# A change to a kernel

A Trainium2 kernel in raw Bass. Each change is traced through the code before it is run; then its result is given, and at the end why.

## The inputs

From the reference program:

~~~python
kernel_name = 'mk_adj_preln_d1_adj_r2_df2ebb'
_drawn_inputs = setup_inputs
def setup_inputs(seed: int=0):
    np.random.seed(seed)
    _w = jnp.asarray
    def _rec_inputs():
        import jax
        import jax.numpy as jnp
        _gk = jax.random.key(seed)
        x = -0.0001538 + 1 * jax.random.normal(jax.random.fold_in(_gk, 1), (32, 256, 384), jnp.float32)
        _a = jax.random.bernoulli(jax.random.fold_in(_gk, 2), 0.0625, (32, 256, 256))
        _a = jnp.logical_or(_a, jnp.eye(256, dtype=bool))
        adj = _a
        return (x, adj)
    x, adj = _rec_inputs()
    def _L0_gnn_setup():
        import jax, jax.numpy as jnp
        import numpy as np
        B, S, H = (4, 1024, 384)
        NUM_HEADS = 6
        HEAD_SIZE = H // NUM_HEADS
        NEG = -9000000000000000.0
        def _heads(x):
            b, s, _ = x.shape
            return x.reshape(b, s, NUM_HEADS, HEAD_SIZE).transpose(0, 2, 1, 3)
        key = jax.random.key(seed)
        ks = jax.random.split(key, 10)
        seq_inputs = jax.random.normal(ks[0], (B, S, H), dtype=jnp.float32)
        gm = jax.random.randint(ks[1], (B, S, S), 0, 2) > 0
        graph_mask = gm | jnp.eye(S, dtype=bool)[None]
        sc = 1.0 / np.sqrt(H)
        Wq = jax.random.normal(ks[2], (H, H), dtype=jnp.float32) * sc
        bq = jnp.zeros((H,), dtype=jnp.float32)
        Wk = jax.random.normal(ks[3], (H, H), dtype=jnp.float32) * sc
        bk = jnp.zeros((H,), dtype=jnp.float32)
        Wv = jax.random.normal(ks[4], (H, H), dtype=jnp.float32) * sc
        bv = jnp.zeros((H,), dtype=jnp.float32)
        Wf = jax.random.normal(ks[5], (H, H), dtype=jnp.float32) * sc
        bf = jnp.zeros((H,), dtype=jnp.float32)
        return {'seq_inputs': seq_inputs, 'Wq': Wq, 'bq': bq, 'Wk': Wk, 'bk': bk, 'Wv': Wv, 'bv': bv, 'Wf': Wf, 'bf': bf, 'graph_mask': graph_mask}
    _L0_gnn_all = _L0_gnn_setup()
    _L0_gnn_in = {k: v for k, v in _L0_gnn_all.items() if k in ('Wq', 'bq', 'Wk', 'bk', 'Wv', 'bv', 'Wf', 'bf')}
    del _L0_gnn_all
    return {'x': x, 'adj': adj, 'L0_gnn_Wq': _L0_gnn_in['Wq'], 'L0_gnn_bq': _L0_gnn_in['bq'], 'L0_gnn_Wk': _L0_gnn_in['Wk'], 'L0_gnn_bk': _L0_gnn_in['bk'], 'L0_gnn_Wv': _L0_gnn_in['Wv'], 'L0_gnn_bv': _L0_gnn_in['bv'], 'L0_gnn_Wf': _L0_gnn_in['Wf'], 'L0_gnn_bf': _L0_gnn_in['bf']}
def setup_inputs(seed=0):
    import zlib
    import numpy as np
    out = dict(_drawn_inputs(seed))
    spreads = {'L0_gnn_bq': (0.0, 0.8),
     'L0_gnn_bk': (0.0, 0.8),
     'L0_gnn_bv': (0.0, 0.1),
     'L0_gnn_bf': (0.0, 0.1)}
    factors = {}
    for name, (base, spread) in spreads.items():
        noise = np.random.default_rng([zlib.crc32(name.encode()), seed]).standard_normal(out[name].shape)
        drawn = base * np.exp(spread * noise) if base else spread * noise
        out[name] = jnp.asarray(drawn.astype(out[name].dtype))
    for name, factor in factors.items():
        out[name] = (out[name] * factor).astype(out[name].dtype)
    return out
~~~

## The kernel

This version passes the check below. Parts that the changes do not touch are left out, as marked.

~~~python
# ... lines 1 to 3 stand in the diff
F32 = mybir.dt.float32
F16 = mybir.dt.float16
I32 = mybir.dt.int32
ALU = mybir.AluOpType
ACT = mybir.ActivationFunctionType
AX_X = mybir.AxisListType.X
ALL_MAX = bass.bass_isa.ReduceOp.max
P = 128
HEADS = 6
EPS = 1e-5
# ... lines 14 to 25 stand in the diff
    C = H // P
# ... lines 27 to 32 stand in the diff
        def sb(name, shape, dt):
            return ctx.enter_context(nc.sbuf_tensor(name, shape, dt))
        def bank(name):
            return ctx.enter_context(nc.psum_tensor(name, [P, 512], F32))
        def sem(name):
            return ctx.enter_context(nc.semaphore(name))
        w_raw = sb("w_raw", [P, 4, C, H], F32)
        w_hi = sb("w_hi", [P, 4, C, H], F16)
        w_lo = sb("w_lo", [P, 4, C, H], F16)
# ... lines 42 to 47 left out
        bf_full = sb("bf_full", [P, H], F32)
        zeros = sb("zeros", [P, P], F32)
        ident = sb("ident", [P, P], F32)
# ... lines 51 to 62 left out
        logit_product = sb("logit_product", [P, 2], F32)
# ... lines 64 to 72 stand in the diff
        var_s = sb("var_s", [P, QT], F32)
# ... lines 74 to 111 stand in the diff
        pool_const = sem("pool_const")
# ... lines 113 to 118 left out
        w_lo_ready = sem("w_lo_ready")
# ... lines 120 to 123 left out
        moments = sem("moments")
# ... lines 125 to 128 left out
        residual_ready = sem("residual_ready")
# ... lines 130 to 133 left out
        qk32_ready = sem("qk32_ready")
        qk_hi_ready = sem("qk_hi_ready")
        qk_lo_ready = sem("qk_lo_ready")
        v_ready = sem("v_ready")
        v_hi_ready = sem("v_hi_ready")
        v_lo_ready = sem("v_lo_ready")
# ... lines 140 to 148 stand in the diff
        ct_ready = sem("ct_ready")
        ct_hi_ready = sem("ct_hi_ready")
        ct_lo_ready = sem("ct_lo_ready")
        out_ready = sem("out_ready")
# ... lines 153 to 176 stand in the diff
            return f_scale[:, 0:1] if n == 3 else qkv_scale[:, n:n + 1]
# ... lines 178 to 189 stand in the diff
        out_v = out.rearrange("b (t p) h -> b t p h", p=P)
        block = ctx.enter_context(nc.Block())
# ... lines 192 to 212 stand in the diff
                sp.dma_start(dst, src.rearrange("(c p) -> p c", p=P),
                             allow_slow_non_contiguous=True).then_inc(small_in, 16)
            load_x(Batch(0, 0))
# ... lines 216 to 220 left out
            sp.dma_start(bf_row[:], bf.rearrange("(a n) -> a n", a=1)).then_inc(small_in, 16)
# ... lines 222 to 245 stand in the diff
        @block.gpsimd
        def _(pool):
            def normalise(b):
                wait(pool, var_ready, b.count(2, 2))
                pool.tensor_tensor(rstd[:], var_s[:], half[:], ALU.pow).then_inc(rstd_ready, 1)
                pool.wait_ge(rstd_ready, b.count(1, 1))
# ... lines 252 to 261 stand in the diff
                    pool.tensor_scalar(mask[b.parity][:, t], adj_in[b.parity][:, t], -1.0,
                                       mask_scale[:, 0:1], ALU.add, ALU.mult).then_inc(mask_ready, 1)
            def split_lo(b, j):
                wait(pool, qk_hi_ready, b.count(C, j + 1))
# ... lines 266 to 276 stand in the diff
            pool.wait_ge(pool_const, 3)
            pool.affine_select(out=ident[:], in_=ident[:], compare_op=ALU.not_equal, fill=1.0, base=0,
                               pattern=[[-1, P]], channel_multiplier=1).then_inc(pool_const, 1)
            normalise(Batch(0, 0))
            pool.wait_ge(peak_ready, 6)
# ... lines 282 to 319 stand in the diff
                for n in range(2):
                    act.activation(qk32[j][:, n], R_QK[j][:, n * S:(n + 1) * S], ACT.Identity,
                                   bias=qk_bias_s[:, n, j:j + 1], scale=qkv_ratio[:, n:n + 1])\
                       .then_inc(qk32_ready, 1)
            def v_hi_part(b, t):
                wait(act, v_ready, b.count(2, t + 1))
                act.activation(v_hi[b.parity][:, t, :, 0:D], R_V[t][:, 0:H].rearrange("p (h d) -> p h d", d=D),
                               ACT.Copy, scale=qkv_ratio[:, 2:3]).then_inc(v_hi_ready, 1)
            def context_hi(b, t):
                wait(act, ct_ready, b.count(2, t + 1))
                act.activation(ct_hi[t][:].rearrange("p c q -> p (c q)"), R_CT[t][:, 0:H],
                               ACT.Copy).then_inc(ct_hi_ready, 1)
            def weights_hi(n, cols=slice(0, H)):
                act.activation(w_hi[:, n, :, cols], w_raw[:, n, :, cols], ACT.Copy,
                               scale=w_scale(n)).then_inc(w_hi_ready, 1)
            act.wait_ge(dve_chain, 1)
            act.wait_ge(small_in, 64)
            for c in range(C):
                act.activation(bv_wide[:, c], zeros[:], ACT.Identity,
                               bias=bv_col[:, c:c + 1]).then_inc(wide_ready, 1)
            h_hi_part(Batch(0, 0))
# ... lines 341 to 346 left out
            act.wait_ge(factors_ready, 2)
# ... lines 348 to 398 stand in the diff
# ... lines 399 to 404 left out
            def mask_and_max(b, u):
                t, j = u // C, u % C
# ... lines 407 to 430 stand in the diff
                dve.tensor_copy(split[j][:, 1:3], qk32[j][:]).then_inc(qk_hi_ready, 1)
            def v_lo_part(b, t):
                wait(dve, v_hi_ready, b.count(2, t + 1))
                dve.scalar_tensor_tensor(
                    out=v_lo[b.parity][:, t], in0=R_V[t][:, 0:H].rearrange("p (h d) -> p h d", d=D),
                    scalar=qkv_ratio[:, 2:3], in1=v_hi[b.parity][:, t, :, 0:D],
                    op0=ALU.mult, op1=ALU.subtract).then_inc(v_lo_ready, 1)
            def divide(b, t):
                wait(dve, ctx_ready, b.count(UNITS, C * (t + 1)))
                dve.reciprocal(inv_sum[t][:], ctx_ps[:, :, D]).then_inc(inv_ready, 1)
                dve.wait_ge(inv_ready, b.count(2, t + 1))
                dve.tensor_tensor(context[t][:], ctx_ps[:, :, 0:D],
                                  inv_sum[t][:].unsqueeze(2).to_broadcast([P, HEADS, D]),
                                  ALU.mult).then_inc(context_ready, 1)
            def context_lo(b, t):
                wait(dve, ct_hi_ready, b.count(2, t + 1))
                dve.tensor_tensor(ct_lo[t][:].rearrange("p c q -> p (c q)"), R_CT[t][:, 0:H],
                                  ct_hi[t][:].rearrange("p c q -> p (c q)"),
                                  ALU.subtract).then_inc(ct_lo_ready, 1)
            def finish(b, t):
                wait(dve, out_ready, b.count(2, t + 1))
# ... lines 452 to 463 stand in the diff
                    dve.bn_aggr(out=mean_var[:, t], in_=stats[:, t]).then_inc(moments, 1)
                dve.wait_ge(moments, b.count(4, 4))
                wait(dve, norm_ready, b.count(2, 0))
                dve.tensor_scalar(var_s[:], mean_var[:, :, 1], EPS, H_SCALE ** -2, ALU.add,
                                  ALU.mult).then_inc(var_ready, 1)
                dve.tensor_scalar(neg_mean[:], mean_var[:, :, 0], -1.0, None,
                                  ALU.mult).then_inc(var_ready, 1)
# ... lines 471 to 480 left out
            def weights_lo(n, nth, cols=slice(0, H)):
                dve.wait_ge(w_hi_ready, nth)
                dve.scalar_tensor_tensor(
                    out=w_lo[:, n, :, cols], in0=w_raw[:, n, :, cols], scalar=w_scale(n),
                    in1=w_hi[:, n, :, cols], op0=ALU.mult, op1=ALU.subtract).then_inc(w_lo_ready, 1)
            for t in range(QT):
# ... lines 487 to 489 left out
            for p in range(2):
                dve.memset(v_hi[p][:, :, :, D:V1], 1.0).then_inc(ones_ready, 1)
# ... lines 492 to 498 stand in the diff
# ... lines 499 to 502 left out
            h_lo_part(Batch(0, 0))
            dve.wait_ge(peaks_joined, 1)
            step(dve.tensor_scalar(qkv_bound[:, 0:3], qkv_peak_all[:, 0:3], LEAST, None, ALU.max),
                 dve.scalar_tensor_tensor(out=qkv_bound[:, 3:6], in0=qkv_peak_all[:, 0:3], scalar=float(H),
                                          in1=qkv_peak_all[:, 3:6], op0=ALU.mult, op1=ALU.add))
# ... lines 508 to 512 left out
            step(dve.scalar_tensor_tensor(out=qkv_ratio[:], in0=qkv_scale[:, 3:6], scalar=1.0 / H_SCALE,
# ... lines 514 to 517 left out
                 dve.tensor_scalar(qk_bias_s[:, 1], qk_bias[:, 1], qkv_scale[:, 4:5], None, ALU.mult))
            dve.tensor_scalar(logit_unscale[:], logit_product[:, 0:1], -1.0 / D ** 0.5, None,
                              ALU.mult).then_inc(factors_ready, 1)
            dve.tensor_scalar(mask_scale[:], logit_product[:, 1:2], -NEG * D ** 0.5, None,
                              ALU.mult).then_inc(factors_ready, 1)
            dve.wait_ge(factors_ready, 2)
            def scale_output():
# ... lines 525 to 527 left out
                step(dve.tensor_tensor(out_unscale[:], qkv_unscale[:, 5:6], f_unscale[:], ALU.mult))
# ... lines 529 to 604 stand in the diff
            def three(out_ap, a_hi, a_lo, m_hi, m_lo, first, last):
                pe.matmul(out_ap, a_hi, m_hi, start=first, stop=False)
                pe.matmul(out_ap, a_hi, m_lo, start=False, stop=False)
                return pe.matmul(out_ap, a_lo, m_hi, start=False, stop=last)
            def transpose_h(b):
# ... lines 610 to 616 stand in the diff
                            mm = pe.transpose(dst[:, o:o + P], normed[:, t, c * P:(c + 1) * P], ident[:])
                    mm.then_inc(ht_ready, 1)
# ... lines 619 to 651 stand in the diff
                    wait(pe, heads_placed[j], b.count(4 * 16, 4 * 16))
                wait(pe, logits_ready, b.count(2 * UNITS, 2 * u - 2))
                for a in range(2):
                    h = heads[b.parity][:, 2 * j + a]
                    q = h[:, 0, t * P:(t + 1) * P]
                    o = score_bank[u % 2][:, a * S:(a + 1) * S]
# ... lines 658 to 675 stand in the diff
                    wait(pe, context_ready, b.count(2, t))
# ... lines 677 to 683 stand in the diff
                        mm = pe.matmul(ctx_ps[:, h], lo, vh, start=False, stop=(s == QT - 1))
# ... lines 685 to 700 stand in the diff
                mm.then_inc(out_ready, 1)
            pe.wait_ge(dve_chain, 1)
            for _ in range(WARM_UPS):
                pe.matmul(ring[2][:, 0:P], zeros[:], zeros[:], start=True, stop=True)
            pe.wait_ge(pool_const, 4)
            transpose_h(Batch(0, 0))
            pe.wait_ge(small_in, 64)
            pe.matmul(ctx_bank[:, 0:H], ones_row[:], bf_row[:], start=True, stop=False)
            pe.wait_ge(wide_ready, C)
            pe.wait_ge(w_in[3], 16)
            for c in range(C):
                mm = pe.matmul(ctx_bank[:, 0:H], bv_wide[:, c], w_raw[:, 3, c], start=False, stop=(c == C - 1))
            mm.then_inc(bias_ps_ready, 1)
# ... lines 714 to 783 stand in the diff
        'L0_gnn_Wf', 'L0_gnn_bf']
def kernel(**inputs):
    import numpy as _np
    import concourse.bacc as _bacc
    from concourse import mybir as _mybir
    from concourse.bass_utils import run_bass_kernel_spmd as _run
# ... lines 790 to 799 left out
~~~

## The check

Each version is built for the chip and then run in the instruction-level simulator with its race detector on. The run must end, and the outputs must be finite and agree with the reference within bounds. A version can fail by a data race, a semaphore race, a deadlock, NaN or inf, wrong values, a read of memory that it has not written, or a refusal by the build. The simulator fills memory that was never written with NaN and refuses most reads of bytes that still belong to an earlier tile. The race detector takes semaphore waits and drains, with what follows from them, as order. Queue order serves between TensorE's matmuls and transposes, except in the row-tile case below; on another engine it does not order a compute instruction's write after an earlier compute instruction's read, whatever the distance. It also counts as data races, when nothing orders them, two engines on one PSUM bank and 32-partition quadrant, reads included; two matmuls from different row tiles of one tiling mode into one bank and quadrant; and two Pool instructions in which different Q7 cores both read or both write the same 16 partitions, the cores being counted from each operand's start partition. A wait on an engine's compute instruction covers its earlier compute instructions. Most reads of SBUF or PSUM bytes last written under another tensor's name are refused, padding included.

## Change 1, to the kernel above

~~~diff
--- before.py
+++ after.py
@@ -1,3 +1,4 @@
+import math
 from contextlib import ExitStack
 import concourse.bass as bass
 from concourse import mybir
@@ -14,12 +15,14 @@
 NEG = -9000000000000000.0
 H_SCALE = 2.0 ** 10
 P_SCALE = 2.0 ** 14
+P_RAISE = math.log(P_SCALE)
 TOP = 2.0 ** 14
 LEAST = 2.0 ** -60
 LEAST_QK = 2.0 ** -10
 EXPONENT = 0x7F800000
 WARM_UPS = 22
 FAR = 3.0e38
+RING = 4
 def gnn_attention(nc, x, adj, Wq, bq, Wk, bk, Wv, bv, Wf, bf, out):
     B, S, H = x.shape
     D = H // HEADS
@@ -27,6 +30,7 @@
     QT = S // P
     V1 = D + 1
     UNITS = QT * C
+    LAG = 4
     assert D * 2 == P and QT == 2 and C == 3 and B % 2 == 0
     ctx = ExitStack()
     with ctx:
@@ -64,9 +68,9 @@
         logit_unscale = sb("logit_unscale", [P, 1], F32)
         mask_scale = sb("mask_scale", [P, 1], F32)
         out_unscale = sb("out_unscale", [P, 1], F32)
-        x_in = [sb(f"x_in{p}", [P, QT, H], F32) for p in range(2)]
+        x_in = [sb(f"x_in{p}", [P, QT, H], F32) for p in range(RING)]
         adj_in = [sb(f"adj_in{p}", [P, QT, S], adj.dtype) for p in range(2)]
-        residual = [sb(f"residual{p}", [P, QT, H], F32) for p in range(2)]
+        residual = [sb(f"residual{p}", [P, QT, H], F32) for p in range(RING)]
         mask = [sb(f"mask{p}", [P, QT, S], F32) for p in range(2)]
         stats = sb("stats", [P, QT, 6], F32)
         mean_var = sb("mean_var", [P, QT, 2], F32)
@@ -74,38 +78,39 @@
         neg_mean = sb("neg_mean", [P, QT], F32)
         rstd = sb("rstd", [P, QT], F32)
         normed = sb("normed", [P, QT, H], F32)
-        h_hi = sb("h_hi", [P, C, S], F16)
-        h_lo = sb("h_lo", [P, C, S], F16)
+        h_hi = [sb(f"h_hi{p}", [P, C, S], F16) for p in range(2)]
+        h_lo = [sb(f"h_lo{p}", [P, C, S], F16) for p in range(2)]
         qk32 = [sb(f"qk32_{j}", [P, 2, S], F32) for j in range(C)]
         split = [sb(f"split{j}", [P, 4, S], F16) for j in range(C)]
         heads = [sb(f"heads{p}", [P, HEADS, 3, S], F16) for p in range(2)]
         v_hi = [sb(f"v_hi{p}", [P, QT, HEADS, V1], F16) for p in range(2)]
         v_lo = [sb(f"v_lo{p}", [P, QT, HEADS, D], F16) for p in range(2)]
-        logits = [sb(f"logits{u}", [P, 2, S], F32) for u in range(2)]
-        least = [sb(f"least{u}", [P, 2], F32) for u in range(2)]
-        probs = [sb(f"probs{u}", [P, 2, S], F32) for u in range(2)]
-        pt_hi = [sb(f"pt_hi{u}", [P, 2, QT, P], F16) for u in range(2)]
-        pt_lo = [sb(f"pt_lo{u}", [P, 2, QT, P], F16) for u in range(2)]
+        logits = [sb(f"logits{u}", [P, 2, S], F32) for u in range(3)]
+        least = [sb(f"least{u}", [P, 2], F32) for u in range(3)]
+        raised = [sb(f"raised{u}", [P, 2], F32) for u in range(3)]
+        probs = [sb(f"probs{u}", [P, 2, S], F32) for u in range(3)]
+        p_rows = [sb(f"p_rows{u}", [P, 2, 2, S], F16) for u in range(UNITS)]
+        p_cols = [sb(f"p_cols{u}", [P, 2, 2, QT, P], F16) for u in range(UNITS)]
         inv_sum = [sb(f"inv_sum{t}", [P, HEADS], F32) for t in range(QT)]
         context = [sb(f"context{t}", [P, HEADS, D], F32) for t in range(QT)]
         ct_hi = [sb(f"ct_hi{t}", [P, C, P], F16) for t in range(QT)]
         ct_lo = [sb(f"ct_lo{t}", [P, C, P], F16) for t in range(QT)]
         result = [sb(f"result{t}", [P, H], F32) for t in range(QT)]
         score_bank = [bank("scores0"), bank("scores1")]
-        pt_bank = [bank("probs_t0"), bank("probs_t1")]
         ctx_bank = bank("ctx")
-        ring = [bank("ring0"), bank("ring1"), bank("ring2")]
+        ring = [bank(f"ring{n}") for n in range(5)]
         R_HT = ring[0:2]
-        R_QK = [ring[0], ring[1], ring[1]]
-        R_V = ring[0:2]
-        R_CT = [ring[2], ring[2]]
-        R_OUT = [ring[2], ring[0]]
+        R_QK = [ring[0], ring[3], ring[2]]
+        R_V = [ring[3], ring[2]]
+        R_CT = [ring[1], ring[4]]
+        R_OUT = [ring[1], ring[4]]
         ctx_ps = ctx_bank[:, 0:HEADS * V1].rearrange("p (h d) -> p h d", h=HEADS)
         w_in = [sem(f"w_in{n}") for n in range(4)]
         small_in = sem("small_in")
-        x_loaded = [sem(f"x_loaded{p}") for p in range(2)]
+        x_loaded = [sem(f"x_loaded{p}") for p in range(RING)]
         adj_loaded = [sem(f"adj_loaded{p}") for p in range(2)]
         heads_placed = [sem(f"heads_placed{j}") for j in range(C)]
+        p_placed = [sem(f"p_placed{u}") for u in range(UNITS)]
         out_stored = [sem(f"out_stored{t}") for t in range(QT)]
         zeros_placed = sem("zeros_placed")
         dve_chain = sem("dve_chain")
@@ -140,9 +145,9 @@
         scores_ready = sem("scores_ready")
         logits_ready = sem("logits_ready")
         probs_ready = sem("probs_ready")
-        pt_ready = sem("pt_ready")
-        pt_hi_ready = sem("pt_hi_ready")
-        pt_lo_ready = sem("pt_lo_ready")
+        raised_ready = sem("raised_ready")
+        p_hi_ready = sem("p_hi_ready")
+        p_lo_ready = sem("p_lo_ready")
         ctx_ready = sem("ctx_ready")
         inv_ready = sem("inv_ready")
         context_ready = sem("context_ready")
@@ -153,24 +158,24 @@
         result_ready = sem("result_ready")
         class Batch:
             def __init__(self, i, k):
-                self.i, self.k, self.parity = i, k, k % 2
+                self.i, self.k, self.parity, self.slot = i, k, k % 2, k % RING
             def __add__(self, n):
                 return Batch(self.i, self.k + n)
             def exists(self):
                 return not isinstance(self.i, int) or 0 <= self.k < B
             def index(self):
-                return self.i * 2 + self.k
+                return self.i * RING + self.k
             def count(self, per, extra=0):
                 assert isinstance(self.i, int) or self.k * per + extra > 0
-                return self.i * (2 * per) + (self.k * per + extra)
-            def dma_count(self, per=1):
-                return self.i * (16 * per) + (self.k // 2 + 1) * 16 * per
+                return self.i * (RING * per) + (self.k * per + extra)
+            def dma_count(self, buffers):
+                return self.i * (16 * RING // buffers) + (self.k // buffers + 1) * 16
         def wait(eng, s, value):
             if not isinstance(value, int) or value > 0:
                 eng.wait_ge(s, value)
-        PAIRS_BEFORE_LOOP = 1
-        TURNS = (B - 4) // 2
-        assert PAIRS_BEFORE_LOOP == 1 and TURNS > 0
+        FIRST_IN_LOOP = 3
+        TURNS = (B - 8) // RING
+        assert B % RING == 0 and TURNS > 0
         def pair(j):
             return slice(j * P, (j + 1) * P)
         def w_scale(n):
@@ -178,12 +183,12 @@
         def alone(eng):
             eng.sem_inc(passed, 1)
         def cycles(eng, cycle):
-            for k in (-1, 0):
+            for k in range(-1, FIRST_IN_LOOP):
                 cycle(Batch(0, k))
             with eng.Fori(0, TURNS) as i:
-                cycle(Batch(i, 1))
-                cycle(Batch(i, 2))
-            for k in range(2 * TURNS + 1, B + 1):
+                for n in range(RING):
+                    cycle(Batch(i, FIRST_IN_LOOP + n))
+            for k in range(FIRST_IN_LOOP + RING * TURNS, B + 2):
                 cycle(Batch(0, k))
         x_v = x.rearrange("b (t p) h -> b p t h", p=P)
         adj_v = adj.rearrange("b (t p) k -> b p t k", p=P)
@@ -192,21 +197,28 @@
         @block.sync
         def _(sp):
             def load_x(b):
-                sp.dma_start(x_in[b.parity][:], x_v[b.index()]).then_inc(x_loaded[b.parity], 16)
+                sp.dma_start(x_in[b.slot][:], x_v[b.index()]).then_inc(x_loaded[b.slot], 16)
             def load_adj(b):
                 sp.dma_start(adj_in[b.parity][:], adj_v[b.index()]).then_inc(adj_loaded[b.parity], 16)
             def store(b, t):
                 wait(sp, result_ready, b.count(2, t + 1))
+                alone(sp)
                 sp.dma_start(out_v[b.index(), t], result[t][:]).then_inc(out_stored[t], 16)
             def place_heads(b, j):
                 wait(sp, qk_hi_ready, b.count(C, j + 1))
                 wait(sp, qk_lo_ready, b.count(C, j + 1))
+                alone(sp)
                 for a in range(2):
                     own = slice(D * a, D * a + D)
                     other = slice(D - D * a, 2 * D - D * a)
                     dst, src = heads[b.parity][:, 2 * j + a], split[j]
                     sp.dma_start(dst[own], src[own, 1:4]).then_inc(heads_placed[j], 16)
                     sp.dma_start(dst[other, 0:2], src[own, 0:3:2]).then_inc(heads_placed[j], 16)
+            def transpose_probs(b, u):
+                wait(sp, p_lo_ready, b.count(UNITS, u + 1))
+                alone(sp)
+                sp.dma_start_transpose(p_cols[u][:].rearrange("p w a s q -> p (w a s) q"),
+                                       p_rows[u][:].rearrange("p w a k -> p (w a k)")).then_inc(p_placed[u], 16)
             def load_w(n, W):
                 sp.dma_start(w_raw[:, n], W.rearrange("(c p) n -> p c n", p=P)).then_inc(w_in[n], 16)
             def load_column(dst, src):
@@ -222,24 +234,41 @@
             load_w(2, Wv)
             load_w(3, Wf)
             load_adj(Batch(0, 0))
-            load_x(Batch(0, 1))
+            for k in range(1, RING):
+                load_x(Batch(0, k))
             load_adj(Batch(0, 1))
             def cycle(b):
-                if (b + -1).exists():
-                    store(b + -1, 0)
-                if (b + 3).exists() and (b + 1).exists():
+                here, before, front = b.exists(), (b + -1).exists(), (b + 1).exists()
+                if before:
+                    transpose_probs(b + -1, 4)
+                if b.exists():
+                    place_heads(b, 2)
+                if before:
+                    transpose_probs(b + -1, 5)
+                if here:
+                    transpose_probs(b, 0)
+                if here and (b + 4).exists():
+                    wait(sp, residual_ready, b.count(2, 2))
+                    alone(sp)
+                    load_x(b + 4)
+                if (b + -2).exists():
+                    store(b + -2, 1)
+                if here:
+                    transpose_probs(b, 1)
+                if (b + 3).exists() and front:
                     wait(sp, mask_ready, (b + 1).count(2, 2))
+                    alone(sp)
                     load_adj(b + 3)
                 if (b + 1).exists():
-                    place_heads(b + 1, 0)
-                    place_heads(b + 1, 1)
-                if (b + -1).exists():
-                    store(b + -1, 1)
+                    place_heads((b + 1), 0)
+                if here:
+                    transpose_probs(b, 2)
                 if (b + 1).exists():
-                    place_heads(b + 1, 2)
-                if (b + 3).exists() and (b + 1).exists():
-                    wait(sp, residual_ready, (b + 1).count(2, 2))
-                    load_x(b + 3)
+                    place_heads((b + 1), 1)
+                if here:
+                    transpose_probs(b, 3)
+                if before:
+                    store(b + -1, 0)
             cycles(sp, cycle)
             for t in range(QT):
                 sp.wait_ge(out_stored[t], 16 * (B + 1))
@@ -252,10 +281,10 @@
                 wait(pool, ht_ready, b.count(2, 0))
                 alone(pool)
                 for t in range(QT):
-                    pool.tensor_scalar(normed[:, t], x_in[b.parity][:, t], neg_mean[:, t:t + 1],
+                    pool.tensor_scalar(normed[:, t], x_in[b.slot][:, t], neg_mean[:, t:t + 1],
                                        rstd[:, t:t + 1], ALU.add, ALU.mult).then_inc(norm_ready, 1)
             def make_mask(b):
-                wait(pool, adj_loaded[b.parity], b.dma_count())
+                wait(pool, adj_loaded[b.parity], b.dma_count(2))
                 wait(pool, logits_ready, (b + -1).count(2 * UNITS, 0))
                 alone(pool)
                 for t in range(QT):
@@ -266,11 +295,16 @@
                 pool.tensor_tensor(split[j][:, 0:4:3, :], qk32[j][:], split[j][:, 1:3, :],
                                    ALU.subtract).then_inc(qk_lo_ready, 1)
             def add_bias(b):
-                wait(pool, x_loaded[b.parity], b.dma_count())
-                wait(pool, result_ready, (b + -1).count(2, 0))
+                wait(pool, x_loaded[b.slot], b.dma_count(RING))
+                if (b + -RING).exists():
+                    wait(pool, result_ready, (b + -RING).count(2, 2))
                 for t in range(QT):
-                    pool.tensor_tensor(residual[b.parity][:, t], x_in[b.parity][:, t], bf_full[:],
+                    pool.tensor_tensor(residual[b.slot][:, t], x_in[b.slot][:, t], bf_full[:],
                                        ALU.add).then_inc(residual_ready, 1)
+            def probs_lo(b, u):
+                wait(pool, p_hi_ready, b.count(UNITS, u + 1))
+                pool.tensor_tensor(p_rows[u][:, 1], probs[u % 3][:], p_rows[u][:, 0],
+                                   ALU.subtract).then_inc(p_lo_ready, 1)
             pool.memset(ident[:], 0.0).then_inc(pool_const, 1)
             pool.memset(half[:], -0.5).then_inc(pool_const, 1)
             pool.memset(ones_row[:], 1.0).then_inc(pool_const, 1)
@@ -282,38 +316,51 @@
             pool.partition_all_reduce(qkv_peak_all[:], qkv_peak[:], P, ALL_MAX).then_inc(peaks_joined, 1)
             pool.wait_ge(factors_ready, 2)
             def cycle(b):
-                first, front = b.k == -1, (b + 1).exists()
+                here, before, front = b.exists(), (b + -1).exists(), (b + 1).exists()
+                first = b.k == -1
+                if here:
+                    split_lo(b, 2)
+                if before:
+                    probs_lo(b + -1, 5)
+                if here:
+                    probs_lo(b, 0)
+                if (b + 2).exists():
+                    normalise(b + 2)
+                if here:
+                    probs_lo(b, 1)
                 if front:
                     make_mask(b + 1)
                     split_lo(b + 1, 0)
+                if here:
+                    probs_lo(b, 2)
+                if front:
                     split_lo(b + 1, 1)
-                    if not first:
-                        add_bias(b + 1)
-                if (b + 2).exists():
-                    normalise(b + 2)
-                if front:
-                    split_lo(b + 1, 2)
                     if first:
                         pool.wait_ge(peak_ready, 7)
                         pool.partition_all_reduce(f_peak_all[:], f_peak[:], P, ALL_MAX).then_inc(peaks_joined, 1)
                         pool.wait_ge(bf_ready, 1)
-                        add_bias(b + 1)
+                if here:
+                    probs_lo(b, 3)
+                if front:
+                    add_bias(b + 1)
+                if here:
+                    probs_lo(b, 4)
             cycles(pool, cycle)
         @block.scalar
         def _(act):
             def exps(b, u):
+                wait(act, p_lo_ready, b.count(UNITS, u - 2))
+                wait(act, raised_ready, b.count(UNITS, u + 1))
                 for a in range(2):
-                    wait(act, logits_ready, b.count(2 * UNITS, 2 * u + a + 1))
-                    act.activation(probs[u % 2][:, a], logits[u % 2][:, a], ACT.Exp,
-                                   bias=least[u % 2][:, a:a + 1], scale=-1.0).then_inc(probs_ready, 1)
+                    act.activation(probs[u % 3][:, a], logits[u % 3][:, a], ACT.Exp,
+                                   bias=raised[u % 3][:, a:a + 1], scale=-1.0).then_inc(probs_ready, 1)
             def probs_hi(b, u):
-                wait(act, pt_ready, b.count(UNITS, u + 1))
-                act.activation(pt_hi[u % 2][:].rearrange("p a t q -> p (a t q)"), pt_bank[u % 2][:],
-                               ACT.Copy, scale=P_SCALE).then_inc(pt_hi_ready, 1)
+                wait(act, probs_ready, b.count(2 * UNITS, 2 * u + 2))
+                act.activation(p_rows[u][:, 0], probs[u % 3][:], ACT.Copy).then_inc(p_hi_ready, 1)
             def h_hi_part(b):
                 for n, (c0, c1, src) in enumerate(((0, 2, R_HT[0]), (2, 3, R_HT[1]))):
                     wait(act, ht_ready, b.count(2, n + 1))
-                    act.activation(h_hi[:, c0:c1].rearrange("p c s -> p (c s)"),
+                    act.activation(h_hi[b.parity][:, c0:c1].rearrange("p c s -> p (c s)"),
                                    src[:, 0:(c1 - c0) * S], ACT.Relu).then_inc(h_hi_ready, 1)
             def qk_full(b, j):
                 wait(act, qk_ready, b.count(C, j + 1))
@@ -348,51 +395,46 @@
             def cycle(b):
                 here, before, front = b.exists(), (b + -1).exists(), (b + 1).exists()
                 first = b.k == -1
-                def hi_of(u):
-                    if u == 0:
-                        if before:
-                            probs_hi(b + -1, UNITS - 1)
-                    elif here:
-                        probs_hi(b, u - 1)
-                hi_of(0)
+                if before:
+                    probs_hi(b + -1, 5)
+                if here:
+                    v_hi_part(b, 0)
                 if front and not first:
                     h_hi_part(b + 1)
                 if here:
                     exps(b, 0)
-                hi_of(1)
-                if here:
+                if here:
+                    v_hi_part(b, 1)
+                    probs_hi(b, 0)
                     exps(b, 1)
                 if front:
                     qk_full(b + 1, 0)
-                hi_of(2)
+                if here:
+                    probs_hi(b, 1)
+                if before:
+                    context_hi(b + -1, 0)
                 if here:
                     exps(b, 2)
                 if front:
                     qk_full(b + 1, 1)
-                    if first:
-                        v_hi_part(b + 1, 0)
-                if before:
-                    context_hi(b + -1, 1)
-                hi_of(3)
-                if here:
+                if here:
+                    probs_hi(b, 2)
                     exps(b, 3)
                 if b.k == 0:
                     act.wait_ge(scales_ready, 2)
                     weights_hi(3)
-                hi_of(4)
+                if here:
+                    probs_hi(b, 3)
+                if before:
+                    context_hi(b + -1, 1)
                 if here:
                     exps(b, 4)
+                if here:
+                    probs_hi(b, 4)
                 if front:
                     qk_full(b + 1, 2)
-                    if not first:
-                        v_hi_part(b + 1, 0)
-                hi_of(5)
                 if here:
                     exps(b, 5)
-                if front:
-                    v_hi_part(b + 1, 1)
-                if here:
-                    context_hi(b, 0)
             cycles(act, cycle)
         @block.vector
         def _(dve):
@@ -407,24 +449,21 @@
                 wait(dve, scores_ready, b.count(UNITS, u + 1))
                 if u == 0:
                     wait(dve, mask_ready, b.count(2, 2))
+                wait(dve, probs_ready, b.count(2 * UNITS, 2 * u - 4))
                 alone(dve)
                 for a in range(2):
                     dve.tensor_tensor_reduce(
-                        out=logits[u % 2][:, a], in0=score_bank[u % 2][:, a * S:(a + 1) * S],
+                        out=logits[u % 3][:, a], in0=score_bank[u % 2][:, a * S:(a + 1) * S],
                         in1=mask[b.parity][:, t], scale=logit_unscale[:, 0:1], scalar=FAR,
-                        op0=ALU.add, op1=ALU.min, accum_out=least[u % 2][:, a:a + 1]).then_inc(logits_ready, 1)
-            def probs_lo(b, u):
-                wait(dve, pt_hi_ready, b.count(UNITS, u + 1))
-                dve.scalar_tensor_tensor(
-                    out=pt_lo[u % 2][:].rearrange("p a t q -> p (a t q)"), in0=pt_bank[u % 2][:],
-                    scalar=P_SCALE, in1=pt_hi[u % 2][:].rearrange("p a t q -> p (a t q)"),
-                    op0=ALU.mult, op1=ALU.subtract).then_inc(pt_lo_ready, 1)
+                        op0=ALU.add, op1=ALU.min, accum_out=least[u % 3][:, a:a + 1]).then_inc(logits_ready, 1)
+                dve.wait_ge(logits_ready, b.count(2 * UNITS, 2 * u + 2))
+                dve.tensor_scalar(raised[u % 3][:], least[u % 3][:], P_RAISE, None, ALU.add).then_inc(raised_ready, 1)
             def h_lo_part(b):
                 for n, (c0, c1, src) in enumerate(((0, 2, R_HT[0]), (2, 3, R_HT[1]))):
                     wait(dve, h_hi_ready, b.count(2, n + 1))
                     dve.scalar_tensor_tensor(
-                        out=h_lo[:, c0:c1].rearrange("p c s -> p (c s)"), in0=src[:, 0:(c1 - c0) * S],
-                        scalar=0.0, in1=h_hi[:, c0:c1].rearrange("p c s -> p (c s)"),
+                        out=h_lo[b.parity][:, c0:c1].rearrange("p c s -> p (c s)"), in0=src[:, 0:(c1 - c0) * S],
+                        scalar=0.0, in1=h_hi[b.parity][:, c0:c1].rearrange("p c s -> p (c s)"),
                         op0=ALU.max, op1=ALU.subtract).then_inc(h_lo_ready, 1)
             def qk_hi_part(b, j):
                 wait(dve, qk32_ready, b.count(2 * C, 2 * j + 2))
@@ -452,12 +491,15 @@
                 wait(dve, residual_ready, b.count(2, t + 1))
                 wait(dve, out_stored[t], b.count(16, 16))
                 dve.scalar_tensor_tensor(out=result[t][:], in0=R_OUT[t][:, 0:H], scalar=out_unscale[:, 0:1],
-                                         in1=residual[b.parity][:, t], op0=ALU.mult,
+                                         in1=residual[b.slot][:, t], op0=ALU.mult,
                                          op1=ALU.add).then_inc(result_ready, 1)
-            def layer_stats(b):
-                wait(dve, x_loaded[b.parity], b.dma_count())
-                for t in range(QT):
-                    dve.bn_stats(out=stats[:, t], in_=x_in[b.parity][:, t]).then_inc(moments, 1)
+            def layer_stats(b, parts):
+                if 0 in parts:
+                    wait(dve, x_loaded[b.slot], b.dma_count(RING))
+                for t in parts:
+                    dve.bn_stats(out=stats[:, t], in_=x_in[b.slot][:, t]).then_inc(moments, 1)
+                if 1 not in parts:
+                    return
                 for t in range(QT):
                     dve.wait_ge(moments, b.count(4, t + 1))
                     alone(dve)
@@ -492,7 +534,7 @@
                 for a in range(2):
                     other = slice(D - D * a, 2 * D - D * a)
                     dve.memset(heads[p][other, a:HEADS:2, 2], 0.0).then_inc(zeros_placed, 1)
-            layer_stats(Batch(0, 0))
+            layer_stats(Batch(0, 0), (0, 1))
             weight_peak(0, qkv_peak[:, 0:1])
             weight_peak(1, qkv_peak[:, 1:2])
             dve.wait_ge(small_in, 64)
@@ -529,76 +571,64 @@
             def cycle(b):
                 here, before, front = b.exists(), (b + -1).exists(), (b + 1).exists()
                 first = b.k == -1
-                def lo_of(u):
-                    if u == 0:
-                        if before:
-                            probs_lo(b + -1, UNITS - 1)
-                    elif here:
-                        probs_lo(b, u - 1)
                 if here:
                     mask_and_max(b, 0)
+                if before:
+                    divide(b + -1, 0)
                 if front and not first:
                     h_lo_part(b + 1)
-                lo_of(0)
-                if before:
-                    finish(b + -1, 0)
                 if first:
                     weights_lo(0, 3, pair(1))
                     weights_lo(1, 4, pair(1))
                     weights_lo(2, 5)
                 if here:
                     mask_and_max(b, 1)
-                lo_of(1)
-                if front:
-                    qk_hi_part(b + 1, 0)
+                    v_lo_part(b, 0)
+                    v_lo_part(b, 1)
                 if first:
                     weights_lo(0, 6, pair(2))
                     weights_lo(1, 7, pair(2))
-                if before:
-                    divide(b + -1, 1)
-                if b.k == 0:
                     dve.wait_ge(bias_ps_ready, 1)
                     dve.tensor_copy(bf_full[:], ctx_bank[:, 0:H]).then_inc(bf_ready, 1)
+                if b.k == 0:
                     scale_output()
                 if here:
                     mask_and_max(b, 2)
-                lo_of(2)
+                if front:
+                    qk_hi_part(b + 1, 0)
+                if before:
+                    context_lo(b + -1, 0)
+                if (b + -2).exists():
+                    finish(b + -2, 1)
+                if first:
+                    layer_stats(b + 2, (0, 1))
+                if (b + 3).exists():
+                    layer_stats(b + 3, (0,))
+                if here:
+                    mask_and_max(b, 3)
+                if before:
+                    divide(b + -1, 1)
                 if front:
                     qk_hi_part(b + 1, 1)
                 if first:
-                    v_lo_part(b + 1, 0)
-                if before:
-                    context_lo(b + -1, 1)
-                if here:
-                    mask_and_max(b, 3)
-                lo_of(3)
-                if (b + 2).exists():
-                    layer_stats(b + 2)
-                if before:
-                    finish(b + -1, 1)
-                if first:
                     weight_peak(3, f_peak[:])
                 if here:
                     mask_and_max(b, 4)
-                lo_of(4)
                 if b.k == 0:
                     weights_lo(3, 8, pair(0))
                     weights_lo(3, 8, pair(1))
-                if front:
-                    qk_hi_part(b + 1, 2)
-                    if not first:
-                        v_lo_part(b + 1, 0)
-                if here:
-                    divide(b, 0)
+                if before:
+                    finish(b + -1, 0)
+                if before:
+                    context_lo(b + -1, 1)
                 if here:
                     mask_and_max(b, 5)
-                lo_of(5)
                 if b.k == 0:
                     weights_lo(3, 8, pair(2))
                 if front:
-                    v_lo_part(b + 1, 1)
-                if here:
-                    context_lo(b, 0)
+                    qk_hi_part(b + 1, 2)
+                if (b + 3).exists():
+                    layer_stats(b + 3, (1,))
             cycles(dve, cycle)
         @block.tensor
         def _(pe):
@@ -610,7 +640,10 @@
                 for t in range(QT):
                     wait(pe, norm_ready, b.count(2, t + 1))
                 for n, (c0, c1, dst) in enumerate(((0, 2, R_HT[0]), (2, 3, R_HT[1]))):
-                    wait(pe, v_lo_ready, (b + -1).count(2, n + 1))
+                    if n == 0 and (b + -1).exists():
+                        wait(pe, qk32_ready, (b + -1).count(2 * C, 2))
+                    if n == 1 and (b + -2).exists():
+                        wait(pe, result_ready, (b + -2).count(2, 1))
                     for c in range(c0, c1):
                         for t in range(QT):
                             o = (c - c0) * S + t * P
@@ -619,33 +652,29 @@
             def project_qk(b, j, parts=(0, 1)):
                 if j == 0:
                     wait(pe, h_lo_ready, b.count(2, 2))
-                if j == 2 and 0 in parts:
-                    wait(pe, qk32_ready, b.count(2 * C, 4))
+                if 0 in parts and j > 0 and (b + -1).exists():
+                    wait(pe, v_lo_ready, (b + -1).count(2, j))
                 for n in parts:
                     if not (b + -1).exists():
                         pe.wait_ge(w_lo_ready, 2 * j + n + (2 if j == C - 1 else 1))
                     for c in range(C):
                         col = pair(j)
                         mm = three(R_QK[j][:, n * S:(n + 1) * S], w_hi[:, n, c, col], w_lo[:, n, c, col],
-                                   h_hi[:, c], h_lo[:, c], c == 0, c == C - 1)
+                                   h_hi[b.parity][:, c], h_lo[b.parity][:, c], c == 0, c == C - 1)
                 if 1 in parts:
                     mm.then_inc(qk_ready, 1)
-            def project_v(b, t):
+            def project_v(b, t, chunks=range(C)):
                 if not (b + -1).exists():
                     pe.wait_ge(w_lo_ready, 5)
                     pe.wait_ge(ones_ready, 2)
-                if t == 0:
-                    if not (b + -1).exists():
-                        pe.wait_ge(qk32_ready, 2)
-                    elif (b + -2).exists():
-                        wait(pe, result_ready, (b + -2).count(2, 2))
-                else:
-                    wait(pe, qk32_ready, b.count(2 * C, 6))
-                for c in range(C):
+                if 0 in chunks:
+                    wait(pe, qk32_ready, b.count(2 * C, 4 + 2 * t))
+                for c in chunks:
                     tok = slice(t * P, (t + 1) * P)
-                    mm = three(R_V[t][:, 0:H], h_hi[:, c, tok], h_lo[:, c, tok],
+                    mm = three(R_V[t][:, 0:H], h_hi[b.parity][:, c, tok], h_lo[b.parity][:, c, tok],
                                w_hi[:, 2, c], w_lo[:, 2, c], c == 0, c == C - 1)
-                mm.then_inc(v_ready, 1)
+                if C - 1 in chunks:
+                    mm.then_inc(v_ready, 1)
             def scores(b, u):
                 t, j = u // C, u % C
                 if t == 0:
@@ -658,18 +687,9 @@
                     pe.matmul(o, q, h[:, 1], start=True, stop=False)
                     mm = pe.matmul(o, q, h[:, 2], start=False, stop=True)
                 mm.then_inc(scores_ready, 1)
-            def transpose_probs(b, u):
-                wait(pe, pt_lo_ready, b.count(UNITS, u - 1))
-                for a in range(2):
-                    wait(pe, probs_ready, b.count(2 * UNITS, 2 * u + a + 1))
-                    for s in range(QT):
-                        o = (a * QT + s) * P
-                        mm = pe.transpose(pt_bank[u % 2][:, o:o + P], probs[u % 2][:, a, s * P:(s + 1) * P],
-                                          ident[:])
-                mm.then_inc(pt_ready, 1)
             def apply_probs(b, u):
                 t, j = u // C, u % C
-                wait(pe, pt_lo_ready, b.count(UNITS, u + 1))
+                wait(pe, p_placed[u], b.count(16, 16))
                 if u == 0:
                     wait(pe, v_lo_ready, b.count(2, 2))
                 if j == 0:
@@ -677,7 +697,7 @@
                 for a in range(2):
                     h = 2 * j + a
                     for s in range(QT):
-                        hi, lo = pt_hi[u % 2][:, a, s], pt_lo[u % 2][:, a, s]
+                        hi, lo = p_cols[u][:, 0, a, s], p_cols[u][:, 1, a, s]
                         vh, vl = v_hi[b.parity][:, s, h], v_lo[b.parity][:, s, h]
                         pe.matmul(ctx_ps[:, h], hi, vh, start=(s == 0), stop=False)
                         pe.matmul(ctx_ps[:, h, 0:D], hi, vl, start=False, stop=False)
@@ -685,16 +705,14 @@
                 mm.then_inc(ctx_ready, 1)
             def transpose_context(b, t):
                 wait(pe, context_ready, b.count(2, t + 1))
-                if t == 1:
-                    wait(pe, result_ready, b.count(2, 1))
+                if t == 1 and (b + -1).exists():
+                    wait(pe, result_ready, (b + -1).count(2, 2))
                 for c in range(C):
                     mm = pe.transpose(R_CT[t][:, c * P:(c + 1) * P],
                                       context[t][:, 2 * c:2 * c + 2].rearrange("p h d -> p (h d)"), ident[:])
                 mm.then_inc(ct_ready, 1)
             def project_out(b, t):
                 wait(pe, ct_lo_ready, b.count(2, t + 1))
-                if t == 1 and (b + 2).exists():
-                    wait(pe, qk32_ready, (b + 2).count(2 * C, 2))
                 for c in range(C):
                     mm = three(R_OUT[t][:, 0:H], ct_hi[t][:, c], ct_lo[t][:, c],
                                w_hi[:, 3, c], w_lo[:, 3, c], c == 0, c == C - 1)
@@ -714,70 +732,47 @@
             def cycle(b):
                 here, before, front = b.exists(), (b + -1).exists(), (b + 1).exists()
                 first = b.k == -1
-                def transpose_of(u):
-                    if u == 0:
+                def attend(u):
+                    if here:
+                        scores(b, u)
+                    if u < LAG:
                         if before:
-                            transpose_probs(b + -1, UNITS - 1)
+                            apply_probs(b + -1, UNITS - LAG + u)
                     elif here:
-                        transpose_probs(b, u - 1)
-                def apply_of(u):
-                    if u < 2:
-                        if before:
-                            apply_probs(b + -1, UNITS - 2 + u)
-                    elif here:
-                        apply_probs(b, u - 2)
-                if here:
-                    scores(b, 0)
-                transpose_of(0)
-                apply_of(0)
+                        apply_probs(b, u - LAG)
+                attend(0)
                 if front and not first:
                     transpose_h(b + 1)
+                if here:
+                    project_v(b, 1)
+                attend(1)
+                if front:
+                    project_qk(b + 1, 0)
+                attend(2)
+                if before:
+                    transpose_context(b + -1, 0)
+                if front:
+                    project_qk(b + 1, 1)
+                attend(3)
+                if b.k == 1:
+                    pe.wait_ge(w_lo_ready, 10)
                 if before:
                     project_out(b + -1, 0)
-                if here:
-                    scores(b, 1)
-                transpose_of(1)
-                if front:
-                    project_qk(b + 1, 0)
-                apply_of(1)
-                if here:
-                    scores(b, 2)
-                transpose_of(2)
-                if front:
-                    project_qk(b + 1, 1)
-                    if first:
-                        project_v(b + 1, 0)
-                if before:
-                    transpose_context(b + -1, 1)
+                if front:
+                    project_qk(b + 1, 2, (0,))
                 if b.k == 0:
                     pe.wait_ge(bf_ready, 1)
-                apply_of(2)
-                if here:
-                    scores(b, 3)
-                transpose_of(3)
-                if front:
-                    project_qk(b + 1, 2, (0,))
+                attend(4)
+                if before:
+                    transpose_context(b + -1, 1)
+                if front:
+                    project_qk(b + 1, 2, (1,))
+                    project_v(b + 1, 0, (0,))
+                attend(5)
+                if front:
+                    project_v(b + 1, 0, (1, 2))
                 if before:
                     project_out(b + -1, 1)
-                apply_of(3)
-                if here:
-                    scores(b, 4)
-                transpose_of(4)
-                if front:
-                    project_qk(b + 1, 2, (1,))
-                    if not first:
-                        project_v(b + 1, 0)
-                apply_of(4)
-                if here:
-                    scores(b, 5)
-                transpose_of(5)
-                if front:
-                    project_v(b + 1, 1)
-                if here:
-                    transpose_context(b, 0)
-                apply_of(5)
-                if b.k == 0:
-                    pe.wait_ge(w_lo_ready, 10)
             pe.wait_ge(zeros_placed, 4)
             cycles(pe, cycle)
 _INS = ['x', 'adj', 'L0_gnn_Wq', 'L0_gnn_bq', 'L0_gnn_Wk', 'L0_gnn_bk', 'L0_gnn_Wv', 'L0_gnn_bv',
~~~

### Trace

1. Hunks in order.
- `P_RAISE`, `RING = 4` and `LAG = 4` are added. `x_in`, `residual` and `x_loaded` go from 2 to 4.
- `h_hi`/`h_lo` double. `logits`, `least` and `probs` become 3 deep, and `raised`, `p_rows` and `p_cols` are new.
- PSUM: the `pt_bank` pair goes and `ring` grows from 3 banks to 5, with new R_QK, R_V, R_CT and R_OUT maps.
- Semaphores: `p_placed`, `raised_ready`, `p_hi_ready` and `p_lo_ready` are new; the `pt_*` ones go.
- `Batch` counts by RING; `cycles` runs -1..2, a loop of 6 turns over 3..26, then 27..33.
- SP gains `transpose_probs` (DMA transposes) and a new order.
- Pool gains `probs_lo` and a new order. ACT's `exps` and `probs_hi` are rewritten.
- DVE writes `raised`, splits `layer_stats` in parts, and moves `finish(b-2,1)`.
- PE: waits change in `transpose_h`, `project_qk`, `project_v` and `transpose_context`, one goes from `project_out`, and the order is new.

2. Batch arithmetic. TURNS = (32-8)//4 = 6. `dma_count(4)` for batch 0 is 16 and for batch 4 is 32. For a loop batch with k = 4 and i = 0 it is (4//4+1)*16 = 32, which agrees. `dma_count(2)` adds 32 per turn of four batches, two loads per parity. The slots repeat every 4, so parity and slot are constant across turns. The count assertion stays positive: the smallest argument in the loop is `(b + -RING)` at b+1 = 4, giving 0*2+2 = 2.

3. PSUM space: 2 score banks, 1 ctx bank and 5 ring banks make 8 banks of 2 KiB, which is the Trainium skill's total in its PSUM page. It fits exactly.

4. Probability buffers. Does `probs_hi(b,u)` overwrite `p_rows[u]` while the DMA transpose of batch b-1 still reads it? It waits `probs_ready`, which follows `raised_ready`, then `scores_ready` for (b,u). On PE, `scores(b,u)` is issued after `apply_probs(b-1,u)`: u=0 and 1 were applied in attend(4) and attend(5) of cycle b-1, and u=2..5 in attend(0..3) of cycle b. That apply waited `p_placed[u]`. The same chain protects `p_cols[u]`. For `probs[u % 3]`, `exps` waits `p_lo_ready` at 6b+u-2, covering unit u-3, whose `probs_lo` itself followed `probs_hi`. For `logits` and `raised`, DVE waits `probs_ready` at 12b+2u-4, again unit u-3. These hold.

5. DMA transpose legality. The source is 2-byte fp16 `[128, 1024]`, the destination is SBUF `[128, 8, 128]`, and the issuer is SP only. The Trainium skill's DMA page asks for HWDGE, a 2-byte dtype and an SBUF destination, and warns against two transposing streams; there is one here. Block (w,a,s) lands as k within s by q, which `p_cols[u][:, 0, a, s]` reads. The scale: exp(-logit + least + ln 2^14) peaks near 16384, finite in fp16, and the ones column carries the same factor, so division cancels it.

6. x ring. `load_x(b+4)` waits `residual_ready` at 2b+2. Pool's `add_bias(b)` follows its `normalise(b)`, which followed `var_ready` of b, hence the stats reads. All three readers of the slot are behind that wait.

7. Ring banks on PE, written out for cycle b:
 - `scores(b,0)`, `apply(b-1,2)`
 - `transpose_h(b+1)`: ring0, then ring1
 - `project_v(b,1)`: ring2
 - attend(1), `project_qk(b+1,0)`: ring0
 - attend(2), `transpose_context(b-1,0)`: ring1, `project_qk(b+1,1)`: ring3
 - attend(3), `project_out(b-1,0)`: ring1
 - `project_qk(b+1,2)` first half: ring2
 - attend(4), `transpose_context(b-1,1)`: ring4, and so on
 - `project_out(b-1,1)`: ring4, at the end.

8. Ring0 in `transpose_h`: `wait(pe, qk32_ready, (b + -1).count(2 * C, 2))`. Called with b+1, this asks 6b+2, ACT's two copies of `R_QK[0]` of batch b, done from cycle b-1's projection. It can be met.

9. Ring1 in `transpose_h`: `if n == 1 and (b + -2).exists(): wait(pe, result_ready, (b + -2).count(2, 1))`. The callee's b is the cycle's b+1, so `b + -2` is the cycle's b-1, and the value is 2(b-1)+1. Which instruction supplies it, and can it run before PE passes this point?
 - Cycle -1: `first`, so no `transpose_h`.
 - Cycle 0: `transpose_h(1)`; batch -1 does not exist, so there is no wait.
 - Cycle 1: `transpose_h(2)`; batch 0 exists, so PE waits `result_ready >= 1`.

10. Supplier of that increment. `result_ready` is incremented in `finish`, whose first call is `finish(b + -1, 0)` in DVE cycle 1 with b-1 = 0, placed after `mask_and_max(b, 4)`. `finish(b + -2, 1)` in DVE cycle 1 is for batch -1, which does not exist. In cycle 0 `before` is false. So the value is 0 when PE reaches the wait. `finish(0,0)` begins with `wait(dve, out_ready, b.count(2, t + 1))`, which is 1. The first `out_ready` comes from `project_out(b + -1, 0)` in PE cycle 1, after attend(3), hence behind the wait on the same PE queue.

11. Does an initial increment of `result_ready` exist in omitted lines? The other users deny an offset: `store` waits `b.count(2, t + 1)` before sending `result[t]` of that batch, and `add_bias` waits `(b + -RING).count(2, 2)`. The offset-carrying `out_stored` shows as 16*(B+1) at the end, and `result_ready` shows nothing of that kind.

12. The stop, followed through the engines. PE has issued `scores(1,0)`, `apply_probs(0,2)` and the n=0 half of `transpose_h(2)`, and sits at `result_ready >= 1`. DVE gets through `mask_and_max(1,0)` and `divide(0,0)`, then `h_lo_part(2)` needs `h_hi_ready`; ACT's `h_hi_part(2)` needs the second `ht_ready` of batch 2, which PE has not given. DVE therefore does not even reach unit 1, let alone `finish(0,0)`. ACT is held at the same place. The cycle is closed: PE waits on DVE, and DVE waits on PE.

13. Remaining places, briefly. `transpose_context(b-1,1)` waits `result_ready` of b-2 at 2, supplied by `finish(b-2,1)` after unit 2 of the same cycle, while PE is past attend(4); its `out_ready` dates from the end of cycle b-1, so this one can be met. `project_qk(b+1,1)` and `project_qk(b+1,2)` wait `v_lo_ready` of b at 1 and 2, given after unit 1 on DVE; met.

14. Weighing. Buffers, counts and operands traced are sound, but the ring1 wait names a result whose production stands later on the same PE queue. It is met in cycle 1 on every schedule and needs no timing. No race or wrong value found precedes it. The forecast is that the run stops in a deadlock with PE at `transpose_h` of batch 2.

Verdict before the run: it deadlocks (chance of passing: 3 in 100).

### Result

The version deadlocked.

~~~text
DeadlockException: Deadlock detected!
simulate(): machine quiescent with 31 timeline(s) still parked — deadlock:
  core 0 I-136: parked on SemWait { wait: SyncWait { sync_type: semaphore, id: 157, ant_name: Some("p_lo_ready"), wait_mode: sem_ge_imm, wait_value: Some(7), wait_reg: None }, receive_overhead_ns: 0 }
  core 0 I-1484: parked on SemWait { wait: SyncWait { sync_type: semaphore, id: 142, ant_name: Some("ht_ready"), wait_mode: sem_ge_imm, wait_value: Some(6), wait_reg: None }, receive_overhead_ns: 8 }
  core 0 I-2471: parked on SemWait { wait: SyncWait { sync_type: semaphore, id: 143, ant_name: Some("h_hi_ready"), wait_mode: sem_ge_imm, wait_value: Some(6), wait_reg: None }, receive_overhead_ns: 7 }
  core 0 I-3901: parked on SemWait { wait: SyncWait { sync_type: semaphore, id: 165, ant_name: Some("result_ready"), wait_mode: sem_ge_imm, wait_value: Some(1), wait_reg: None }, receive_overhead_ns: 29 }
[cut]
~~~

## Trying a fix

Steps 9, 10 and 12 found it. The cut message shows PE at `result_ready` 1, ACT at `ht_ready` 6, DVE at `h_hi_ready` 6 and SP at `p_lo_ready` 7. Ring1's preceding reader is `finish` of part 0 three batches back, so the index must be -3.

~~~diff
--- before.py
+++ after.py
@@ -643,6 +643,6 @@
                     if n == 0 and (b + -1).exists():
                         wait(pe, qk32_ready, (b + -1).count(2 * C, 2))
-                    if n == 1 and (b + -2).exists():
-                        wait(pe, result_ready, (b + -2).count(2, 1))
+                    if n == 1 and (b + -3).exists():
+                        wait(pe, result_ready, (b + -3).count(2, 1))
                     for c in range(c0, c1):
                         for t in range(QT):
~~~

In PE cycle c, `transpose_h(c+1)` now waits for `finish(c-2, 0)`, whose `project_out` stands in PE cycle c-1, so the closed cycle opens. That finish is the last reader of ring1, so overwriting it stays ordered. The smallest count in the loop is 3, and the other ring waits name earlier work. The remaining risk is a fault hidden behind the stop, in the DMA transposes or in left-out waits; the traced orders show none. Chance of passing: 87 in 100.

The patched version passed the check.

The run confirms that the ring1 wait can be met, with no further fault shown; the patched version was not run on a chip. The patch cures the deadlock without extra order: the wait is still there, now on the bank's last reader. It gives up nothing of the change, neither the ring map nor the deeper buffers. The printed code shows no other place to mend.

## Why change 1 failed

The rule comes from the code: a wait on PE cannot be met by work behind it on PE's in-order stream. A chip would hang too (not run), since the cycle lies in the program's own semaphores.

Before the change, ring1's transposes waited for `v_lo_ready` of the previous batch, whose `project_v` PE had issued one cycle earlier. The new map makes `finish` of part 0 the bank's last reader, and that runs a cycle later than the new wait assumed.

The trace in hindsight. The forecast was right. Step 9 decided it by shifting the callee's b, and steps 10 and 12 followed the supplier to `project_out` behind the wait and predicted where ACT and DVE would halt.

Step 11 rested partly on left-out lines, arguing from `store` and `add_bias` that `result_ready` has no initial increment; PE parked on a wait for only 1 settles that. The waits closed in steps 8 and 13 stay as they are in the patched version, which passes. No second fault was named, and none showed.

To carry over. When a software pipeline is re-staggered and a PSUM bank gets a new map, substitute the caller's batch into each reuse wait. Then check that neither the instruction supplying the awaited count nor anything that must run before it stands behind the wait on the waiting engine's own queue, from the first cycle in which the wait is active.
